# A change to a kernel

A Trainium2 kernel in raw Bass. Each change is traced through the code before it is run; then its result is given, and at the end why.

## The inputs

From the reference program:

~~~python
kernel_name = 'mk_adaln_d1_jaxref_r8_2598e1'
~~~

The reference program's inputs, by name, type and shape:

~~~text
L0_attn_x: float32 [16, 256, 256]
L0_attn_w0: float32 [2, 128, 128]
L0_attn_w1: float32 [2, 128, 128]
L0_attn_w2: float32 [2, 128, 128]
L0_attn_W_qkv: float32 [256, 768]
L0_attn_W_lr: float32 [256, 6]
L0_attn_b_lr: float32 [6]
L0_attn_W_proj: float32 [256, 256]
L0_attn_onorm_w: float32 [128]
L0_ffn_gate_w: float32 [64, 256]
L0_ffn_w_gate: float32 [64, 176, 256]
L0_ffn_w_up: float32 [64, 176, 256]
L0_ffn_w_down: float32 [64, 256, 176]
L0_ffn_sh_gate: float32 [352, 256]
L0_ffn_sh_up: float32 [352, 256]
L0_ffn_sh_down: float32 [256, 352]
L0_c: float32 [16, 256]
L0_wmod: float32 [256, 1536]
~~~

## The kernel

This version passes the check below. Parts that the changes do not touch are left out, as marked.

~~~python
from contextlib import ExitStack
import numpy as np
import concourse.bass as bass
from concourse import mybir
F32 = mybir.dt.float32
BF16 = mybir.dt.bfloat16
I32 = mybir.dt.int32
ACT = mybir.ActivationFunctionType
ALU = mybir.AluOpType
AX_X = mybir.AxisListType.X
P = 128
B, L, D = 16, 256, 256
H, HD = 2, 128
KD = D // P
N = B * L
UPB = L // P
NLR = 3 * H
CH = 64
NC = L // CH
BG = 4
NG = B // BG
E, TOPK = 64, 6
F, FS = 176, 352
CAP = 2 * ((N * TOPK + E - 1) // E)
CT = CAP // P
TT = N // P
# ... lines 27 to 32 stand in the diff
FIRST = 4
LATE = 2
ROW = D + 8
ZR = CT // 2
ROWS_KEPT = 10
# ... lines 38 to 48 left out
class PhaseSems:
    def __init__(self, nc):
        self.nc, self.taken = nc, []
    def __enter__(self):
        return self
# ... lines 54 to 59 stand in the diff
            self.nc.all_engine_barrier(sem_only=True)
class Sig:
    def __init__(self, sems, name, per, step=1, ahead=False):
        self.sem = sems.take(name)
        self.per, self.step, self.off = per, step, per if ahead else 0
# ... lines 65 to 83 left out
def make_identity(nc, pool, ident, done, value=1.0):
    pool.memset(ident, 0.0).then_inc(done, 1)
    pool.wait_ge(done, 1)
    pool.affine_select(out=ident, in_=ident, compare_op=ALU.not_equal, fill=value, base=0,
                       pattern=[[-1, P]], channel_multiplier=1).then_inc(done, 1)
def phase_qkv(nc, T, first, firstT, wproj, onorm, wgate):
    NX, NY = 5, 3
    NQ = 3 * D + NLR
    with ExitStack() as ctx:
        sems = ctx.enter_context(PhaseSems(nc))
        def sb(name, shape, dt=F32):
            return ctx.enter_context(nc.sbuf_tensor("q_" + name, shape, dt))
        def ps(name, shape, dt=F32):
            return ctx.enter_context(nc.psum_tensor("q_" + name, shape, dt))
        ident = sb("ident", [P, P])
# ... lines 99 to 117 left out
        low = sb("low", [P, TT, NLR])
        lr = sb("lr", [P, TT, NLR])
        tT = sb("tT", [P, 2, 3 * H, UPB, P])
        half = sb("half", [P, UPB, 4])
# ... lines 122 to 125 left out
        wload, id_done, consts, c_in, m_in, n_in, c_silu, m_made, m_kept, n_made, n_kept, n_out = (sems.take("q_" + n) for n in (
            "wload", "ident", "consts", "c_in", "m_in", "n_in", "c_silu", "m_made", "m_kept", "n_made", "n_kept", "n_out"))
        neg_d, exp_d, ln_d, lr_d, lr_out, first_in = (sems.take("q_" + n) for n in ("neg", "exp", "ln", "lr", "lr_out", "first_in"))
        x_in = [sems.take(f"q_x_in{i}") for i in range(NX)]
        kv_out = [sems.take(f"q_kv_out{i}") for i in range(NY)]
        t_out = [sems.take(f"q_t_out{i}") for i in range(2)]
        stat_d, aggr_d, var_d, root_d, xn_d = (sems.take("q_" + n) for n in ("stat", "aggr", "var", "root", "xn"))
        turned_h, kept_h, made_q, silu_d, zl_d = (sems.take("q_" + n) for n in ("th", "kh", "mq", "silu", "zl"))
        sq_d, sum_d, norm_d, eps_d, inv_d, scaled, turned_y, kept_y = (sems.take("q_" + n) for n in (
# ... lines 135 to 141 left out
        def _(sp):
# ... lines 143 to 146 left out
            def store_kv(b):
                sp.wait_ge(scaled, (b + 1) * UPB)
                rows = slice(b * L, (b + 1) * L)
# ... lines 150 to 155 left out
            def load_first(n):
                dst, key = (first, "") if n < 6 else (firstT, "T")
                w, b2 = n % 6 // 2, n % 2
                sp.dma_start(dst[:, w, 2 * b2:2 * b2 + 2, :], T[("w0", "w2", "w1")[w] + key].rearrange("h p n -> p h n")).then_inc(first_in, 16)
# ... lines 160 to 172 left out
            for s in steps:
# ... lines 174 to 185 left out
                if s == 11:
                    sp.dma_start(wproj[:, :, :], T["wproj"].rearrange("(k p) n -> p k n", p=P)).then_inc(first_in, 16)
                    sp.dma_start(onorm[:, :], T["onorm"].rearrange("(p a) -> p a", a=1)).then_inc(first_in, 16)
                    sp.dma_start(wgate[:, :, :], T["gateT"].rearrange("(k p) n -> p k n", p=P)).then_inc(first_in, 16)
# ... lines 190 to 200 left out
        def _(pool):
            make_identity(nc, pool, ident[:, :], id_done)
            pool.memset(half[:, :, :], 0.5).then_inc(consts, 1)
            pool.memset(mhalf[:, :], -0.5).then_inc(consts, 1)
            pool.wait_ge(consts, 2)
            for s in steps:
                if real(s - 2):
                    pool.wait_ge(sum_d, (s - 1) * UPB)
                    pool.tensor_tensor(nrm[:, :, :], ssum[:, :, :], half[:, :, :], ALU.pow).then_inc(norm_d, 1)
# ... lines 210 to 317 left out
        def _(v):
# ... lines 319 to 357 left out
                def step(ins):
                    ins.then_inc(n_kept, 1)
                    done[0] += 1
                    v.wait_ge(n_kept, done[0])
# ... lines 362 to 397 left out
            v.scalar_tensor_tensor(out=lr[:, :, :], in0=zl[:, :, :], scalar=0.0, in1=low[:, :, :],
                                   op0=ALU.max, op1=ALU.add).then_inc(lr_d, 1)
# ... lines 400 to 452 left out
def phase_fast_weights(nc, T, z, key, keys, mask, run, identf, ones, low, rows, dest, first, firstT, wproj, onorm, wgate):
# ... lines 454 to 457 left out
    LOTS, Q = 3, 4
    W0, W2, W1 = range(LOTS)
    M = LOTS * Q
    ITS = NG * NC
    RR = ROWS_KEPT
# ... lines 463 to 465 left out
    with ExitStack() as ctx:
        sems = ctx.enter_context(PhaseSems(nc))
        def sb(name, shape, dt=F32):
            return ctx.enter_context(nc.sbuf_tensor("f_" + name, shape, dt))
        def sig(name, per, step=1):
            return [Sig(sems, f"f_{name}{x}", per, step) for x in range(2)]
# ... lines 472 to 477 left out
        half = sb("half", [P, M])
# ... lines 479 to 517 left out
        consts, initn, firstsq, cleared, carrier = (sems.take("f_" + n) for n in (
# ... lines 519 to 538 left out
        filled, cleared_y, w_scaled, tables = (sems.take("f_side_" + n) for n in (
            "filled", "cleared_y", "w_scaled", "tables"))
        x_in = [sems.take(f"f_x_in{i}") for i in range(4)]
# ... lines 542 to 548 stand in the diff
            "oeps", "xeps", "x1", "norm", "rows", "pick", "place"))
        X1, NORM, ROWS, PICK, PLACE = 2, 2, 2, 6, 5
        block = ctx.enter_context(nc.Block(no_gpsimd_drain=True))
        qkvT = T["qkvT"].rearrange("j d (g x s c t) -> x j d g s c t", g=NG, x=2, s=2, c=NC)
        kvv = T["kv"].rearrange("(g x s c t) n -> x s g c t n", g=NG, x=2, s=2, c=NC)
        lrv = T["lr"].rearrange("(h t) (g x s u) n -> x s g u h t n", t=CH, g=NG, x=2, s=2)
# ... lines 555 to 557 left out
        CLEARS = N * TOPK // (P * ZR)
# ... lines 559 to 576 left out
        def _(sp):
            def load_kv(x, it):
# ... lines 579 to 584 left out
                if it or x:
                    for s2 in range(2):
                        rows = slice(CH * s2, CH * s2 + CH)
                        sp.dma_start(kv[rows, x, :], kvv[x, s2, g, c, :, :]).then_inc(k_in[x].sem, 16)
                        sp.dma_start(lr[rows, x, :], lrv[x, s2, g, c // 2, c % 2, :, :]).then_inc(k_in[x].sem, 16)
# ... lines 590 to 595 left out
            def load_x(i):
# ... lines 597 to 599 left out
                for s2 in range(2):
                    sp.dma_start(xin[CH * s2:CH * s2 + CH, i % 4, :], xv[i % 2, s2, g, c, :, :]).then_inc(x_in[i % 4], 16)
            def load_mod(x, g):
                if g >= 1:
                    sp.wait_ge(rows_d, ROWS * (g * 2 * NC + x - 1))
                for s2 in range(2):
                    sp.dma_start(md[CH * s2:CH * s2 + CH, x, :, :].rearrange("p j n -> p (j n)"),
                                 mv[x, s2, g:g + 1, 0:3, :].rearrange("a j n -> a (j n)").broadcast_to([CH, 3 * D])).then_inc(md_in[x], 16)
            def store_x1(i):
                sp.wait_ge(x1_d, X1 * (i + 1))
                sp.dma_start(T["xh"][i // 2, :, i % 2, 0, :], x1[:, i % 4, :]).then_inc(x1_out[i % 4], 16)
            def store_h(i):
                sp.wait_ge(kept_x, i + 1)
                sp.dma_start(T["xh"][i // 2, :, i % 2, 1, :], h2T[:, i % 4, :, :].rearrange("p k t -> p (k t)")).then_inc(h_out[i % 4], 16)
            def fill(e):
# ... lines 615 to 647 left out
        def _(pe):
            freed = [None, None]
            def spare_bank(b, sem, value):
                if freed[b] is not None:
                    pe.wait_ge(*freed[b])
                freed[b] = (sem, value)
# ... lines 654 to 677 left out
            def grad(x, m, b2, h):
                rows, cols = slice(CH * b2, CH * b2 + CH), slice(h * HD, (h + 1) * HD)
# ... lines 680 to 931 left out
        def _(v):
# ... lines 933 to 1034 left out
            def gate_x(x, it, b):
# ... lines 1036 to 1046 left out
                v.tensor_tensor(x1[:, i % 4, :], pg[:, :], xin[:, i % 4, :], ALU.add).then_inc(x1_d, 1)
# ... lines 1048 to 1055 left out
            def rows_x(x, it):
# ... lines 1057 to 1063 left out
                if i >= RR:
                    v.wait_ge(rows_out[i % RR // 2], 16 * TOPK * 2 * (i // RR))
                    v.wait_ge(turned_x, i - RR + 1)
                v.scalar_tensor_tensor(out=rows[:, i % RR, 0:D], in0=hm[:, :], scalar=roots[:, x, 2:3], in1=md[:, x, 1, :],
                                       op0=ALU.mult, op1=ALU.add).then_inc(rows_d, 1)
            def pick(x, it):
# ... lines 1070 to 1077 left out
                v.tensor_scalar(near[:, x, 0:TOPK], top[:, x, 0:TOPK], top[:, x, 0:1], LEAST, ALU.subtract, ALU.max).then_inc(pick_d, 1)
# ... lines 1079 to 1085 left out
                v.tensor_scalar(mask[:, i, :], marked[:, x, 0:E], 1.5, None, ALU.is_gt).then_inc(pick_d, 1)
                v.wait_ge(pick_d, PICK * (i + 1) - 1)
                v.wait_ge(pick_d, PICK * (i))
                v.tensor_tensor(run[:, i + 1, :], run[:, i, :], mask[:, i, :], ALU.add).then_inc(pick_d, 1)
            def place(x, it):
                i = tile_of(x, it)
                v.wait_ge(kept_l, i + 2)
                v.scalar_tensor_tensor(out=key[:, i, :], in0=lz[:, (i + 1) % 2, E:2 * E], scalar=float(KEEP), in1=ebase[:, :],
                                       op0=ALU.min, op1=ALU.add).then_inc(place_d, 1)
                v.wait_ge(place_d, PLACE * (i + 1) - 4)
                v.tensor_tensor(key[:, i, :], key[:, i, :], mask[:, i, :], ALU.mult).then_inc(place_d, 1)
                v.wait_ge(place_d, PLACE * (i + 1) - 3)
                v.max(keys[:, i, :], key[:, i, :]).then_inc(place_d, 1)
                v.wait_ge(place_d, PLACE * (i + 1) - 2)
                v.tensor_scalar(dest[:, i, :], keys[:, i, :], -1.0, None, ALU.add).then_inc(place_d, 1)
                if i == 0:
                    v.wait_ge(w_scaled, KD + 1)
                v.tensor_tensor(rows[:, i % RR, D:ROW], keys[:, i, :], code[:, i, :], ALU.add).then_inc(place_d, 1)
# ... lines 1104 to 1110 left out
        def _(pool):
            pool.memset(blank[:, :, :], 0.0).then_inc(tables, 1)
            pool.memset(half[:, :], 0.5).then_inc(consts, 1)
            for n, (dst, value) in enumerate(((identb, 1.0), (identf, 1.0), (beta_i, BETA), (gamma_l, GAMMA_L))):
                pool.memset(dst[:, :], 0.0).then_inc(cleared, 1)
                pool.wait_ge(cleared, n + 1)
                pool.affine_select(out=dst[:, :], in_=dst[:, :], compare_op=ALU.not_equal, fill=value, base=0,
                                   pattern=[[-1, P]], channel_multiplier=1).then_inc(consts, 1)
            pool.memset(gamma_r[:, :, :], 0.0).then_inc(cleared, 1)
            pool.wait_ge(cleared, 5)
            pool.affine_select(out=gamma_r[:, :, :], in_=gamma_r[:, :, :], compare_op=ALU.not_equal, fill=GAMMA_R, base=0,
                               pattern=[[0, Q], [-1, P]], channel_multiplier=1).then_inc(consts, 1)
            pool.memset(mhalf[:, :], -0.5).then_inc(tables, 1)
            pool.memset(ones[:, :], 1.0).then_inc(tables, 1)
            pool.memset(low[:, :], 1.0).then_inc(tables, 1)
            pool.memset(run[:, 0, :], 0.0).then_inc(tables, 1)
            pool.memset(z[:, :, E:EP], MARK).then_inc(tables, 1)
            pool.memset(near[:, :, TOPK:8], MARK).then_inc(tables, 1)
# ... lines 1129 to 1131 left out
            pool.memset(later[CH:P, :], float((L - CH) * TOPK)).then_inc(cleared, 1)
            pool.wait_ge(tables, 7)
            pool.wait_ge(cleared, 8)
            pool.affine_select(out=low[:, :], in_=low[:, :], compare_op=ALU.is_gt, fill=0.0, base=0,
                               pattern=[[1, P]], channel_multiplier=-1).then_inc(cleared, 1)
# ... lines 1137 to 1143 left out
            pool.tensor_tensor(wn0[:, :], wss[:, 0, :], half[:, :], ALU.pow).then_inc(initn, 1)
            def root_o(x, it):
# ... lines 1146 to 1149 left out
                pool.tensor_scalar(vary[:, x, 0:2], oss[:, x, :], HD * 1e-5, None, ALU.add).then_inc(oeps_d, 1)
                pool.wait_ge(oeps_d, i + 1)
                pool.tensor_tensor(roots[:, x, 0:2], vary[:, x, 0:2], mhalf[:, :], ALU.pow).then_inc(root_o_d, 1)
            def root_x(x, it):
# ... lines 1154 to 1157 left out
                pool.tensor_scalar(vary[:, x, 2:3], aggr[:, x, 1:2], 1e-5, None, ALU.add).then_inc(xeps_d, 1)
                pool.wait_ge(xeps_d, i + 1)
                pool.tensor_tensor(roots[:, x, 2:3], vary[:, x, 2:3], mhalf[:, 0:1], ALU.pow).then_inc(root_x_d, 1)
            def send(x, it, part):
                lo, hi = quota[2 * it + x]
                parts = [lo + (hi - lo) * n // 6 for n in (0, 1, 5, 6)]
                for j in range(parts[part], parts[part + 1]):
# ... lines 1165 to 1170 left out
                    pool.indirect_dma_start(out=T["buf"], out_offset=bass.IndirectOffsetOnAxis(dest[:, i, k:k + 1], 0),
                                            in_=rows[:, i % RR, :], in_offset=None).then_inc(rows_out[i % RR // 2], 16)
            def root(x, it):
                pool.wait_ge(ssd[x].sem, ssd[x].at(it, 1))
                pool.tensor_tensor(nb[:, x, :], ssb[:, x, :], half[:, :], ALU.pow).then_inc(n1[x].sem, 1)
            def row_root(x, it, m):
                cols = slice(m * Q, (m + 1) * Q)
                pool.wait_ge(wssd[x].sem, wssd[x].at(it, m + 1))
                pool.tensor_tensor(wnr[:, x, cols], wss[:, x, cols], half[:, 0:Q], ALU.pow).then_inc(wn1[x].sem, 1)
# ... lines 1180 to 1183 left out
            quota, sent = {}, 0
            for h in range(2 * (ITS + 6)):
                more = max(0, min(TOPK * (h - 6) - 1, TOPK * (TT - LATE)) - sent)
# ... lines 1187 to 1194 stand in the diff
    down = wexp[0:FH, :, UP:WROW].rearrange("p b (k n) -> p b k n", k=2)
    for c, key in enumerate(("wgT", "wuT")):
        sp.dma_start(up[:, bass.ds(buf, 1), :, c * F:(c + 1) * F].rearrange("p b k n -> p (b k) n"),
                     T[key].rearrange("e (k p) n -> e p k n", p=P)
                     [bass.ds(ex, 1), :, :, :].rearrange("e p k n -> (e p) k n")).then_inc(done, 16)
# ... lines 1200 to 1210 stand in the diff
        eidx = sb("eidx", [P, E])
        count = sb("count", [P, 2])
        counts = sb("counts", [P, P], BF16)
        upto = sb("upto", [P, 2 * E], BF16)
# ... lines 1215 to 1218 left out
        early = sb("early", [P, P], BF16)
        same = sb("same", [P, P], BF16)
        cross = sb("cross", [P, P], BF16)
# ... lines 1222 to 1233 left out
        outside = sb("outside", [P, 2, NT])
# ... lines 1235 to 1238 left out
        psE = ctx.enter_context(nc.psum_tensor("t_psE", [P, 512], F32))
        psT = ctx.enter_context(nc.psum_tensor("t_psT", [P, 512], F32))
        psL = ctx.enter_context(nc.psum_tensor("t_psL", [P, 2, NP], F32))
# ... lines 1242 to 1248 stand in the diff
        def _(v):
            n = [0]
            def step(ins, name=None):
                ins.then_inc(s_v, 1)
                n[0] += 1
                if name:
# ... lines 1255 to 1260 stand in the diff
            v.wait_ge(s_count, 1)
            step(v.tensor_scalar(whole[0:E, :], psN[0:E, 0:1], float(KEEP), float(RT - 1), ALU.min, ALU.add))
            step(v.tensor_scalar(total[:, :], psN[:, P:P + E], float(KEEP), None, ALU.min))
            settle()
            step(v.tensor_scalar(whole[0:E, :], whole[0:E, :], RT.bit_length() - 1, None, ALU.logical_shift_right))
            settle()
            step(v.tensor_scalar(count[0:E, 0:1], whole[0:E, :], 1.0, None, ALU.max))
# ... lines 1268 to 1281 stand in the diff
            v.wait_ge(s_end, 1)
            step(v.tensor_copy(end[:, :], psE[:, 0:2 * E]))
            settle()
            for c in range(TC):
                step(v.scalar_tensor_tensor(out=ended[:, 0, c, :], in0=end[:, 0:E], scalar=tcol[:, c:c + 1], in1=ones[:, 0:E],
# ... lines 1287 to 1289 left out
            settle()
# ... lines 1291 to 1294 left out
            settle()
            step(v.tensor_scalar(col[:, 1, :], step_no[:, :], float(RT), None, ALU.mult))
            step(v.tensor_scalar(back[:, :], step_no[:, :], 1.0, None, ALU.min))
            step(v.tensor_scalar(col[:, 4, :], col[:, 0, :], float(E - 1), 1.0, ALU.min, ALU.add))
            settle()
            step(v.tensor_tensor(left[:, :], left[:, :], col[:, 1, :], ALU.subtract))
            settle()
            step(v.tensor_scalar(left[:, :], left[:, :], 0.0, float(RT), ALU.max, ALU.min))
            settle()
# ... lines 1304 to 1331 left out
            step(v.tensor_scalar(outside[:, 1, :], psL[:, 1, 0:NT], lane[:, 0:1], BIG, ALU.is_le, ALU.mult))
            settle()
            step(v.tensor_tensor(beyond[:, :], outside[:, 0, :], outside[:, 1, :], ALU.max))
            for g in range(NG):
                v.wait_ge(s_rank, g + 1)
                step(v.tensor_scalar(valid[:, g * 2 * NC:(g + 1) * 2 * NC, :].rearrange("p (c x) e -> p x c e", x=2),
                                     psV[:, g, :].rearrange("p (x c e) -> p x c e", x=2, c=NC), float(CAP), None, ALU.is_lt))
            settle()
# ... lines 1340 to 1346 left out
        def _(sp):
            for ex in range(FIRST):
                load_expert(sp, T, wexp, ex, ex, s_w)
            sp.wait_ge(s_w, 48 * FIRST)
        @block.tensor
# ... lines 1352 to 1358 stand in the diff
            for c in range(TC):
                dst = psV[0:1, 2, c * P:(c + 1) * P]
                pe.matmul(dst, colb[:, 0, c:c + 1], perm_s[:, :], start=True, stop=False)
# ... lines 1362 to 1366 left out
            def table(a, n):
                return cols[:, a:a + n, :, :].rearrange("p a c j -> p (a c j)")
            pe.matmul(psT[:, 0:NP], same_s[:, :], table(0, 1), start=True, stop=False)
# ... lines 1370 to 1376 stand in the diff
                    dst = psV[:, g, x * NC * E:(x + 1) * NC * E].rearrange("p (c e) -> p c e", c=NC)
                    mine = mask[:, g * 2 * NC + x:g * 2 * NC + x + 2 * NC - 1:2, :]
                    pe.matmul(dst, early[:, :], mine, start=True, stop=False)
                    pe.matmul(dst[:, 1:NC, :], same[:, :], upto_c[:, 2 * g + x, 1:NC, :], start=False, stop=False)
                    pe.matmul(dst, cross[:, :], all_c[:, 2 * g + x, :].unsqueeze(1).broadcast_to([P, NC, E]), start=False, stop=False)
                    mm = pe.matmul(dst, ones[:, :], ahead[:, 2 * g + x, :].unsqueeze(1).broadcast_to([P, NC, E]), start=False, stop=True)
                mm.then_inc(s_rank, 1)
        @block.gpsimd
# ... lines 1385 to 1425 stand in the diff
        sems = ctx.enter_context(PhaseSems(nc))
        def sb(name, shape, dt=F32):
            return ctx.enter_context(nc.sbuf_tensor("e_" + name, shape, dt))
        def ps(name, shape, dt=F32):
            return ctx.enter_context(nc.psum_tensor("e_" + name, shape, dt))
        xg = [sb(f"xg{i}", [P, ROW]) for i in range(GB)]
# ... lines 1432 to 1445 stand in the diff
        ring = wexp[:, :, :].rearrange("p b n -> p (b n)")
        psX = ps("psX", [P, 2, 512])
        psGU = ps("psGU", [P, 2, 512])
        psH = ps("psH", [P, 2, 512])
        psD = ps("psD", [P, 2, 512])
        carrier, a_carrier, w_in, ready, present, up_kept, down_kept, rank_d, mine_d, goes_d = (sems.take("e_" + n) for n in (
            "carrier", "a_carrier", "w_in", "ready", "present", "up_kept", "down_kept", "rank", "mine", "goes"))
# ... lines 1453 to 1459 stand in the diff
        block = ctx.enter_context(nc.Block(no_gpsimd_drain=True))
        def numbers(engine, table, lo, hi, n):
            _, values = nc.values_load_multi_w_load_instructions(
# ... lines 1463 to 1466 left out
        def real(n, lag):
            return 0 <= n - lag < NT
        @block.sync
        def _(sp):
# ... lines 1471 to 1473 left out
            for ex in range(FIRST, NB):
                load_expert(sp, T, wexp, ex, ex, w_in)
                sp.wait_ge(w_in, (ex - FIRST + 1) * 48)
                sp.sem_inc(ready, 1)
            def load_pair(q):
                sp.dma_start(xh[:, q, :, :, :].rearrange("p t a d -> p (t a d)"),
                             T["xh"][q, :, :, :, :].rearrange("p t a d -> p (t a d)")).then_inc(next_in, 16)
            PER = (E - NB) // (XR - 2)
            for q in range(XR - 2):
                with sp.Fori(NB + q * PER, NB + (q + 1) * PER) as ex:
                    sp.wait_ge(dp, sp.value_load(freed[0:1, bass.ds(ex, 1)], min_val=1, max_val=TILES_AHEAD + NT))
# ... lines 1485 to 1491 left out
            sp.dma_start(wdn[0:TAIL, KS - 1, :], T["sdT"][(KS - 1) * P:FS, :]).then_inc(next_in, 16)
# ... lines 1493 to 1496 left out
        def _(pool):
            pool.iota(rank[:, :], pattern=[[1, TOPK]], base=1, channel_multiplier=0,
                      allow_small_or_imprecise_dtypes=True).then_inc(rank_d, 1)
            def has_come(m):
                pool.wait_ge(ready, pool.value_load(need[0:1, 2 * m + 1:2 * m + 2], min_val=1, max_val=E))
# ... lines 1502 to 1504 left out
            for n in range(NT):
# ... lines 1506 to 1510 left out
                pool.indirect_dma_start(out=T["y"], out_offset=bass.IndirectOffsetOnAxis(goes[:, n:n + 1], 0),
                                        in_=eo[:, n % OB, :], in_offset=None,
                                        bounds_check=N * TOPK - 1, oob_is_err=False).then_inc(out[n % OB], 16)
        @block.tensor
        def _(pe):
# ... lines 1516 to 1536 left out
            def turn_h(n):
# ... lines 1538 to 1540 left out
                pe.transpose(psH[0:FH, n % 2, P:2 * P], hh[:, n % 2, FH:F], ident[:, :]).then_inc(hp, 1)
# ... lines 1542 to 1564 left out
        def _(act):
# ... lines 1566 to 1574 left out
            def keep_out(n):
                act.wait_ge(dp, thru(n))
                if n >= OB:
                    act.wait_ge(out[n % OB], n // OB * 16)
                act.activation(eo[:, n % OB, :], psD[:, n % 2, 0:D], ACT.Copy).then_inc(eod, 1)
            rows, experts = {}, {}
# ... lines 1581 to 1606 left out
            for n in range(-4, NT + 2, 2):
# ... lines 1608 to 1628 left out
                    keep_out(n - 1)
                if real(n, -4):
                    keep_x(n + 4)
# ... lines 1632 to 1639 stand in the diff
                v.sem_inc(s, TILES_AHEAD)
            def weights(n):
                part, tiles = n // 4, slice(n % 4 * 8, n % 4 * 8 + 8)
                pt, wt = p[:, tiles, 0:E], mask[:, tiles, :]
                if part == 0:
                    v.tensor_reduce(tot[:, tiles], pt, AX_X, ALU.add).then_inc(tot_d, 1)
# ... lines 1646 to 1648 left out
                elif part == 2:
                    v.wait_ge(chosen_d, n - 7)
                    v.tensor_reduce(den[:, tiles], pt, AX_X, ALU.add).then_inc(sum_d, 1)
                elif n == 12:
                    v.wait_ge(sum_d, 4)
                    v.scalar_tensor_tensor(out=den[:, :], in0=tot[:, :], scalar=1e-20, in1=den[:, :], op0=ALU.mult, op1=ALU.add).then_inc(den_d, 1)
# ... lines 1655 to 1657 left out
                elif part == 4:
                    v.wait_ge(den_d, 2)
                    v.tensor_tensor(pt, pt, valid[:, tiles, :], ALU.mult).then_inc(valid_d, 1)
# ... lines 1661 to 1673 left out
            def weigh(n):
                if n < WEIGHTS:
                    weights(n)
                if WEIGHTS <= n < WEIGHTS + TT * TOPK:
# ... lines 1678 to 1683 left out
                    v.scalar_tensor_tensor(out=picked[:, m % 2, :], in0=key[:, t, :], scalar=keys[:, t, k:k + 1], in1=p[:, t, 0:E],
                                           op0=ALU.is_equal, op1=ALU.mult, accum_out=wk[:, k, t:t + 1]).then_inc(weighed, 1)
# ... lines 1686 to 1689 left out
            def leave(n):
                v.wait_ge(mine_d, n + 1)
                v.tensor_scalar(goes[:, n:n + 1], xg[n % GB][:, ROW - 1:ROW], mine[:, n % 2:n % 2 + 1], beyond[:, n:n + 1],
                                ALU.add, ALU.max).then_inc(goes_d, 1)
# ... lines 1694 to 1700 left out
            for n in range(-4, NT + 2, 2):
# ... lines 1702 to 1714 left out
                if real(n, 0):
                    hidden(n + 1)
                    experts.update(numbers(mybir.EngineType.DVE, need, 1, E, n))
# ... lines 1718 to 1727 stand in the diff
            return ctx.enter_context(nc.psum_tensor("c_" + name, shape, dt))
        g = sb("g", [P, GR, TOPK, D])
        gb = sb("gb", [P, 2, 2, D])
# ... lines 1731 to 1733 left out
        acc = sb("acc", [P, 3, TOPK, D])
# ... lines 1735 to 1740 left out
        made_gu, silu_d, hs_d, turned, kept, made_d, weighed, gate_d, summed = (sems.take("c_" + n) for n in (
            "gu", "silu", "hs", "turned", "kept", "made", "weighed", "gate", "summed"))
        g_in = [sems.take(f"c_g_in{i}") for i in range(GR)]
        gb_in = [sems.take(f"c_gb_in{i}") for i in range(4)]
        out = [sems.take(f"c_out{i}") for i in range(4)]
        block = ctx.enter_context(nc.Block(no_gpsimd_drain=True))
        yv = T["y"].rearrange("(g x s c t k) d -> x s g c t (k d)", g=NG, x=2, s=2, c=NC, k=TOPK)
        ov = T["out"].rearrange("(g x s) (c t) d -> x s g c t d", x=2, s=2, c=NC)
        mv = T["mod"].rearrange("(g x s) j n -> x s g j n", x=2, s=2)
        def halves():
            return ((0, slice(0, CH)), (1, slice(CH, P)))
# ... lines 1752 to 1754 left out
        def _(sp):
            def load_gb(x, grp):
                if grp >= 2:
                    sp.wait_ge(gate_d, (grp - 1) * 2 * NC - 1 + x)
                for s2, rows in halves():
                    sp.dma_start(gb[rows, x, grp % 2, :], mv[x, s2, grp:grp + 1, 3, :].broadcast_to([CH, D])).then_inc(gb_in[2 * x + grp % 2], 16)
            def load(t):
                x, grp, c = t % 2, t // (2 * NC), t // 2 % NC
                if t >= GR:
                    sp.wait_ge(weighed, (t - GR + 1) * TOPK)
                for s2, rows in halves():
# ... lines 1766 to 1771 stand in the diff
                sp.wait_ge(out[i], 32 * (TT // 4))
        @block.tensor
        def _(pe):
            def gate_up(t):
                if t >= 2:
                    pe.wait_ge(hs_d, t - 1)
                for ps_, lo in ((psG, 0), (psU, FS)):
                    for k in range(KD):
                        mm = pe.matmul(ps_[:, t % 2, 0:FS], xh[:, t // 2, t % 2, 1, k * P:(k + 1) * P], wsh[:, k, lo:lo + FS], start=(k == 0), stop=(k == KD - 1))
                mm.then_inc(made_gu, 1)
            def turn(t):
                pe.wait_ge(hs_d, t + 1)
                if t >= 2:
                    pe.wait_ge(kept, t - 1)
                for k in range(KS):
                    n = P if k < KS - 1 else TAIL
                    mm = pe.transpose(psT[0:n, t % 2, k * P:(k + 1) * P], hs[:, t % 2, k * P:k * P + n], ident[:, :])
                mm.then_inc(turned, 1)
            def down(t):
                pe.wait_ge(kept, t + 1)
                if t >= 2:
                    pe.wait_ge(weighed, (t - 2) * TOPK + 1)
# ... lines 1794 to 1805 left out
        def _(act):
# ... lines 1807 to 1811 left out
            def keep(t):
# ... lines 1813 to 1816 left out
                act.activation(hsT[0:TAIL, t % 2, KS - 1, :], psT[0:TAIL, t % 2, (KS - 1) * P:KS * P], ACT.Copy).then_inc(kept, 1)
            def store(t):
                act.wait_ge(summed, t + 1)
                for s2, rows in halves():
                    act.dma_start(ov[t % 2, s2, t // (2 * NC), t // 2 % NC, :, :], y[rows, t % 4, :]).then_inc(out[t % 4], 16)
# ... lines 1822 to 1829 left out
        def _(v):
# ... lines 1831 to 1835 left out
            def weigh(t, k):
# ... lines 1837 to 1842 left out
                else:
                    v.wait_ge(weighed, t * TOPK + k)
                    before = acc[:, t % 3, k - 1, :]
                v.scalar_tensor_tensor(out=acc[:, t % 3, k, :], in0=g[:, t % GR, k, :], scalar=wk[:, k, t:t + 1], in1=before,
                                       op0=ALU.mult, op1=ALU.add).then_inc(weighed, 1)
# ... lines 1848 to 1854 left out
        def _(pool):
            for t in range(TT):
                x, grp = t % 2, t // (2 * NC)
                pool.wait_ge(weighed, (t + 1) * TOPK)
# ... lines 1859 to 1861 left out
                pool.tensor_tensor(gated[:, t % 2, :], acc[:, t % 3, TOPK - 1, :], gb[:, x, grp % 2, :], ALU.mult).then_inc(gate_d, 1)
# ... lines 1863 to 1865 left out
                pool.tensor_tensor(y[:, t % 4, :], gated[:, t % 2, :], xh[:, t // 2, t % 2, 0, :], ALU.add).then_inc(summed, 1)
SCRATCH_KIND = "Internal"
def scratch_shapes():
    return {"mod": (B, 4, D), "kv": (N, 2 * D), "lr": (P, TT, NLR), "qkvT": (3 * H, HD, N),
            "xh": (TT // 2, P, 2, 2, D), "buf": (BUF_ROWS, ROW), "y": (N * TOPK, D)}
def program(nc, T):
    with ExitStack() as ctx:
        def kept(name, shape, dt=F32):
            return ctx.enter_context(nc.sbuf_tensor(name, shape, dt))
        first = kept("first", [P, 3, 4, P])
        firstT = kept("firstT", [P, 3, 4, P])
        wproj = kept("wproj", [P, KD, D])
        onorm = kept("onorm", [P, 1])
        wgate = kept("wgate", [P, KD, E])
        phase_qkv(nc, T, first, firstT, wproj, onorm, wgate)
        z = kept("z", [P, TT, E + 2])
        key = kept("key", [P, TT, E])
        keys = kept("keys", [P, TT, 8])
        mask = kept("mask", [P, TT, E], BF16)
        run = kept("run", [P, TT + 1, E], BF16)
        ident = kept("ident", [P, P])
        ones = kept("ones", [P, P], BF16)
# ... lines 1888 to 1894 stand in the diff
        beyond = kept("beyond", [P, NT])
        need = kept("need", [1, 2 * NT], I32)
        first_row = kept("first_row", [1, 2 * NT], I32)
        freed = kept("freed", [1, E], I32)
# ... lines 1899 to 1908 stand in the diff
        ("wproj", "L0_attn_W_proj", None), ("onorm", "L0_attn_onorm_w", None),
        ("gateT", "L0_ffn_gate_w", (1, 0)), ("wgT", "L0_ffn_w_gate", (0, 2, 1)), ("wuT", "L0_ffn_w_up", (0, 2, 1)),
        ("wdT", "L0_ffn_w_down", (0, 2, 1)), ("sgT", "L0_ffn_sh_gate", (1, 0)), ("suT", "L0_ffn_sh_up", (1, 0)),
        ("sdT", "L0_ffn_sh_down", (1, 0)), ("cT", "L0_c", (1, 0)), ("wmod", "L0_wmod", None)]
def kernel(**inputs):
# ... lines 1914 to 1919 left out
    for key, name, perm in _INS:
        a = _np.asarray(inputs[name])
        a = _np.ascontiguousarray(a if perm is None else _np.transpose(a, perm))
        arrays[f"in_{key}"] = a
        tensors[key] = nc.dram_tensor(f"in_{key}", a.shape, _mybir.dt.from_np(a.dtype), kind="ExternalInput").ap()
    for key, shape in scratch_shapes().items():
        tensors[key] = nc.dram_tensor(f"scratch_{key}", shape, F32, kind=SCRATCH_KIND).ap()
    tensors["out"] = nc.dram_tensor("out_0_dram", (B, L, D), F32, kind="ExternalOutput").ap()
# ... lines 1928 to 1930 left out
~~~

## The check

Each version is built for the chip and then run in the instruction-level simulator with its race detector on. The run must end, and the outputs must be finite and agree with the reference within bounds. A version can fail by a data race, a semaphore race, a deadlock, NaN or inf, wrong values, a read of memory that it has not written, or a refusal by the build. The simulator fills memory that was never written with NaN and refuses most reads of bytes that still belong to an earlier tile. The race detector takes semaphore waits and drains, with what follows from them, as order. Queue order serves between TensorE's matmuls and transposes, except in the row-tile case below; on another engine it does not order a compute instruction's write after an earlier compute instruction's read, whatever the distance. It also counts as data races, when nothing orders them, two engines on one PSUM bank and 32-partition quadrant, reads included; two matmuls from different row tiles of one tiling mode into one bank and quadrant; and two Pool instructions in which different Q7 cores both read or both write the same 16 partitions, the cores being counted from each operand's start partition. A wait on an engine's compute instruction covers its earlier compute instructions. Most reads of SBUF or PSUM bytes last written under another tensor's name are refused, padding included.

## Change 1, to the kernel above

~~~diff
--- before.py
+++ after.py
@@ -27,6 +27,7 @@
 RT = P // 2
 NT = -(-((N * TOPK + E * (RT - 1)) // RT) // 16) * 8
 WRING = 8
+OB = 4
 UP = 2 * F * KD
 WROW = UP + 2 * D
 IN_RANGE = "route clips the table's entries to these bounds"
@@ -54,6 +55,8 @@
     def take(self, name):
         self.taken.append(self.nc.alloc_semaphore(name))
         return self.taken[-1]
+    def adopt(self, open_ones):
+        self.taken.extend(open_ones)
     def __exit__(self, *failed):
         if not failed[0]:
             self.nc.clear_and_free_semaphores(self.taken)
@@ -542,7 +545,7 @@
         md_in = [sems.take(f"f_md_in{i}") for i in range(2)]
         x1_out = [sems.take(f"f_x1_out{i}") for i in range(4)]
         h_out = [sems.take(f"f_h_out{i}") for i in range(4)]
-        rows_out = [sems.take(f"f_rows_out{i}") for i in range(RR // 2)]
+        rows_out = [nc.alloc_semaphore(f"f_rows_out{i}") for i in range(RR // 2)]
         osq_d, on_d, kept_o, kept_x, kept_l, turned_o, made_p, turned_x, made_l, root_o_d, root_x_d = (sems.take("f_side_" + n) for n in (
             "osq", "on", "kept_o", "kept_x", "kept_l", "turned_o", "made_p", "turned_x", "made_l", "root_o", "root_x"))
         oeps_d, xeps_d, x1_d, norm_d, rows_d, pick_d, place_d = (sems.take("f_side_" + n) for n in (
@@ -1187,8 +1190,7 @@
                 quota[h], sent = (sent, sent + more), sent + more
             in_order(POOL_ORDER, {
                 "root_o": root_o, "root_x": root_x, "send": send,"root": root, "row_root": row_root, "renorm": renorm})
-            for i in range(RR // 2):
-                pool.wait_ge(rows_out[i], 16 * TOPK * len([j for j in range(TT - LATE) if j % RR // 2 == i]))
+    return rows_out
 def load_expert(sp, T, wexp, ex, buf, done):
     FH = F // 2
     up = wexp[:, :, 0:UP].rearrange("p b (k n) -> p b k n", k=KD)
@@ -1200,11 +1202,12 @@
     sp.dma_start(down[:, bass.ds(buf, 1), :, :].rearrange("p b k n -> p (b k) n"),
                  T["wdT"].rearrange("e (k p) n -> e p k n", p=FH)
                  [bass.ds(ex, 1), :, :, :].rearrange("e p k n -> (e p) k n")).then_inc(done, 16)
-def phase_route(nc, T, ident, z, mask, run, ones, low, valid, slot, beyond, need, first_row, freed, wexp, rows, dest):
+def phase_route(nc, T, ident, z, mask, run, ones, low, valid, slot, beyond, need, first_row, freed, wexp, rows, dest, rows_out):
     TC = -(-NT // RT)
     NP = TC * RT
     with ExitStack() as ctx:
         sems = ctx.enter_context(PhaseSems(nc))
+        sems.adopt(rows_out)
         def sb(name, shape, dt=F32):
             return ctx.enter_context(nc.sbuf_tensor("t_" + name, shape, dt))
         whole = sb("whole", [P, 1], I32)
@@ -1242,7 +1245,6 @@
         psV = ctx.enter_context(nc.psum_tensor("t_psV", [P, 4, 512], F32))
         s_pool, s_count, s_end, s_row, s_left, s_v, s_exp, s_rank, s_w, s_sent = (sems.take("t_" + n) for n in (
             "pool", "count", "end", "row", "left", "v", "exp", "rank", "w", "sent"))
-        s_half = sems.take("t_half")
         block = ctx.enter_context(nc.Block(no_gpsimd_drain=True))
         marks = {}
         @block.vector
@@ -1255,6 +1257,8 @@
                     marks[name] = n[0]
             def settle():
                 v.wait_ge(s_v, n[0])
+            step(v.tensor_tensor(upto[0:E, 0:E], low[0:E, 0:E], ident[0:E, 0:E], ALU.add))
+            step(v.tensor_copy(upto[0:E, E:2 * E], ident[0:E, 0:E]))
             step(v.memset(freed[:, 0:WRING], TILES_AHEAD))
             step(v.tensor_tensor(pairs[:, :], ident[:, 0:RT], ident[:, RT:P], ALU.add))
             step(v.tensor_copy(perm[:, :].rearrange("p (j h) -> p j h", h=2), ident[:, :].rearrange("p (h j) -> p j h", h=2)))
@@ -1268,14 +1272,22 @@
             settle()
             step(v.tensor_scalar(counts[0:E, :], ones[0:E, :], count[0:E, 0:1], None, ALU.mult), "counts")
             step(v.tensor_scalar(perm_s[:, :], perm[:, :], float(STRETCH), None, ALU.mult))
+            step(v.memset(same[:, :], 0.0))
+            step(v.memset(cross[:, :], 0.0))
+            step(v.tensor_copy(early[:, :], low[:, :]))
+            settle()
+            for h in range(2):
+                half = slice(h * CH, (h + 1) * CH)
+                step(v.memset(same[half, half], 1.0))
+            step(v.memset(cross[0:CH, CH:P], 1.0))
+            step(v.memset(early[0:CH, CH:P], 0.0))
             tiles = mask[:, :, :].rearrange("p (g c x) e -> p g x c e", g=NG, x=2)
             earlier = upto_c[:, :, :, :].rearrange("p (g x) c e -> p g x c e", x=2)
             for g in range(NG):
                 step(v.tensor_copy(earlier[:, g, :, 1, :], tiles[:, g, :, 0, :]))
-            v.wait_ge(s_pool, 8)
+            v.wait_ge(s_pool, 3)
             step(v.tensor_scalar(tcol[RT:P, :], tcol[RT:P, :], float(1 - P), None, ALU.add))
             step(v.tensor_scalar(lane[RT:P, :], lane[RT:P, :], -float(RT), None, ALU.add))
-            v.wait_ge(s_half, 2)
             step(v.tensor_scalar(same_s[:, :], same[:, :], float(STRETCH), None, ALU.mult))
             settle()
             step(v.tensor_scalar(minus[:, :], lane[:, 0:1], -1.0, None, ALU.mult))
@@ -1352,7 +1364,6 @@
         def _(pe):
             pe.matmul(psN[0:E, 0:1], run[:, TT, :], ones[:, 0:1], start=True, stop=True)
             pe.matmul(psN[:, P:P + E], ones[:, :], run[:, TT, :], start=True, stop=True).then_inc(s_count, 1)
-            pe.wait_ge(s_pool, 5)
             pe.wait_ge(s_v, marks["counts"])
             pe.matmul(psE[:, 0:2 * E], counts[0:E, :], upto[0:E, :], start=True, stop=True).then_inc(s_end, 1)
             pe.wait_ge(s_v, marks["colb"])
@@ -1370,7 +1381,6 @@
             pe.matmul(psT[:, 0:NP], same[:, :], table(1, 1), start=False, stop=False)
             pe.matmul(psT[:, 0:NP], same[:, :], table(2, 1), start=False, stop=True)
             pe.matmul(psL[:, :, :].rearrange("p a n -> p (a n)"), same[:, :], table(2, 2), start=True, stop=True).then_inc(s_left, 1)
-            pe.wait_ge(s_half, 5)
             pe.wait_ge(s_v, marks["ahead"])
             for g in range(NG):
                 for x in range(2):
@@ -1385,41 +1395,21 @@
         def _(pool):
             pool.iota(eidx[:, :], pattern=[[1, E]], base=0, channel_multiplier=0,
                       allow_small_or_imprecise_dtypes=True).then_inc(s_pool, 1)
-            pool.memset(upto[:, 0:E], 1.0).then_inc(s_pool, 1)
-            pool.memset(upto[:, E:2 * E], 0.0).then_inc(s_pool, 1)
-            pool.wait_ge(s_pool, 3)
-            pool.affine_select(out=upto[:, 0:E], in_=upto[:, 0:E], compare_op=ALU.is_gt, fill=0.0, base=1,
-                               pattern=[[1, E]], channel_multiplier=-1).then_inc(s_pool, 1)
-            pool.affine_select(out=upto[:, E:2 * E], in_=upto[:, E:2 * E], compare_op=ALU.not_equal, fill=1.0, base=0,
-                               pattern=[[-1, E]], channel_multiplier=1).then_inc(s_pool, 1)
             pool.iota(tcol[:, :], pattern=[[P, TC]], base=0, channel_multiplier=2,
                       allow_small_or_imprecise_dtypes=True).then_inc(s_pool, 1)
             pool.iota(lane[:, :], pattern=[[1, 2]], base=0, channel_multiplier=1,
                       allow_small_or_imprecise_dtypes=True).then_inc(s_pool, 1)
-            pool.memset(same[:, :], 0.0).then_inc(s_pool, 1)
-            pool.memset(cross[:, :], 0.0).then_inc(s_pool, 1)
-            pool.wait_ge(s_pool, 9)
-            for h in range(2):
-                half = slice(h * CH, (h + 1) * CH)
-                if h:
-                    pool.wait_ge(s_half, h)
-                pool.memset(same[half, half], 1.0).then_inc(s_half, 1)
-            pool.wait_ge(s_half, 2)
-            pool.memset(cross[0:CH, CH:P], 1.0).then_inc(s_half, 1)
-            pool.wait_ge(s_half, 3)
-            pool.tensor_copy(early[:, :], low[:, :]).then_inc(s_half, 1)
-            pool.wait_ge(s_half, 4)
-            pool.memset(early[0:CH, CH:P], 0.0).then_inc(s_half, 1)
             for i in range(TT - LATE, TT):
                 for k in range(TOPK):
                     pool.indirect_dma_start(out=T["buf"], out_offset=bass.IndirectOffsetOnAxis(dest[:, i, k:k + 1], 0),
                                             in_=rows[:, i % ROWS_KEPT, :], in_offset=None).then_inc(s_sent, 16)
             pool.wait_ge(s_sent, 16 * TOPK * LATE)
-def phase_experts(nc, T, ident, slot, beyond, need, first_row, freed, p, mask, valid, key, keys, wk, wexp, wsh, wdn, xh):
+            for i in range(ROWS_KEPT // 2):
+                pool.wait_ge(rows_out[i], 16 * TOPK * len([j for j in range(TT - LATE) if j % ROWS_KEPT // 2 == i]))
+def phase_experts(nc, T, ident, slot, beyond, need, first_row, freed, p, mask, valid, key, keys, wk, wexp, wsh, wdn, xh, eo, goes):
     NB = WRING
     FH = F // 2
     GB = 8
-    OB = 4
     SEEN = 6
     WEIGHTS = 28
     with ExitStack() as ctx:
@@ -1432,14 +1422,12 @@
         rank = sb("rank", [P, TOPK])
         ranked = sb("ranked", [P, 2, TOPK])
         mine = sb("mine", [P, 2])
-        goes = sb("goes", [P, NT], I32)
         tot = sb("tot", [P, TT])
         den = sb("den", [P, TT])
         xT = sb("xT", [P, 4, KD, P])
         sgm = sb("sgm", [P, 2, F])
         hh = sb("hh", [P, 2, F])
         hT = sb("hT", [P, 2, 2, P])
-        eo = sb("eo", [P, OB, D])
         picked = sb("picked", [P, 2, E])
         up2 = sb("up2", [P, 2, UP])
         down2 = sb("down2", [FH, 2, 2 * D])
@@ -1453,7 +1441,7 @@
         tot_d, chosen_d, sum_d, den_d, valid_d, weight_d = (sems.take("e_" + n) for n in (
             "tot", "chosen", "sum", "den", "valid", "weight"))
         gi = [sems.take(f"e_gi{i}") for i in range(GB)]
-        out = [sems.take(f"e_out{i}") for i in range(OB)]
+        out = [nc.alloc_semaphore(f"e_out{i}") for i in range(OB)]
         xp, xd, gup, sgd, hd, hp, htd, dp, eod = (sems.take("e_" + n) for n in (
             "xp", "x", "gup", "sg", "h", "hp", "ht", "dp", "eo"))
         weighed, next_in = sems.take("e_weighed"), sems.take("e_next_in")
@@ -1632,8 +1620,6 @@
                     keep_x(n + 5)
                 if real(n, -8):
                     load_x(n + 9, 1)
-            for b in range(OB):
-                act.wait_ge(out[b], 16 * (NT // OB))
         @block.vector
         def _(v):
             for s in (hd, htd):
@@ -1718,10 +1704,12 @@
                     keep_down(n)
                     keep_down(n + 1)
             v.wait_ge(weighed, TT * TOPK)
-def phase_combine(nc, T, ident, wk, wsh, wdn, xh):
+    return out
+def phase_combine(nc, T, ident, wk, wsh, wdn, xh, placed):
     GR = 5
     with ExitStack() as ctx:
         sems = ctx.enter_context(PhaseSems(nc))
+        sems.adopt(placed)
         def sb(name, shape, dt=F32):
             return ctx.enter_context(nc.sbuf_tensor("c_" + name, shape, dt))
         def ps(name, shape, dt=F32):
@@ -1766,6 +1754,8 @@
                     sp.dma_start(g[rows, t % GR, :, :].rearrange("p k d -> p (k d)"), yv[x, s2, grp, c, :, :]).then_inc(g_in[t % GR], 16)
                 if t % (2 * NC) < 2:
                     load_gb(x, grp)
+            for s in placed:
+                sp.wait_ge(s, 16 * (NT // OB))
             for t in range(TT):
                 load(t)
             for i in range(4):
@@ -1888,7 +1878,7 @@
         low = kept("low", [P, P], BF16)
         rows = kept("rows", [P, ROWS_KEPT, ROW])
         dest = kept("dest", [P, TT, 8], I32)
-        phase_fast_weights(nc, T, z, key, keys, mask, run, ident, ones, low, rows, dest, first, firstT, wproj, onorm, wgate)
+        rows_out = phase_fast_weights(nc, T, z, key, keys, mask, run, ident, ones, low, rows, dest, first, firstT, wproj, onorm, wgate)
         valid = kept("valid", [P, TT, E], BF16)
         wk = kept("wk", [P, TOPK, TT])
         slot = kept("slot", [P, NT])
@@ -1899,10 +1889,13 @@
         wsh = kept("wsh", [P, KD, 2 * FS])
         wdn = kept("wdn", [P, KS, D])
         xh = kept("xh", [P, XR, 2, 2, D])
+        eo = kept("eo", [P, OB, D])
+        goes = kept("goes", [P, NT], I32)
         with nc.sbuf_tensor("wexp", [P, WRING, WROW], F32) as wexp:
-            phase_route(nc, T, ident, z, mask, run, ones, low, valid, slot, beyond, need, first_row, freed, wexp, rows, dest)
-            phase_experts(nc, T, ident, slot, beyond, need, first_row, freed, z, mask, valid, key, keys, wk, wexp, wsh, wdn, xh)
-        phase_combine(nc, T, ident, wk, wsh, wdn, xh)
+            phase_route(nc, T, ident, z, mask, run, ones, low, valid, slot, beyond, need, first_row, freed, wexp, rows, dest, rows_out)
+            placed = phase_experts(nc, T, ident, slot, beyond, need, first_row, freed, z, mask, valid, key, keys, wk, wexp, wsh, wdn, xh,
+                                   eo, goes)
+        phase_combine(nc, T, ident, wk, wsh, wdn, xh, placed)
 _INS = [("x", "L0_attn_x", None), ("w0", "L0_attn_w0", None), ("w1", "L0_attn_w1", None), ("w2", "L0_attn_w2", None),
         ("w0T", "L0_attn_w0", (0, 2, 1)), ("w1T", "L0_attn_w1", (0, 2, 1)), ("w2T", "L0_attn_w2", (0, 2, 1)),
         ("wqkv", "L0_attn_W_qkv", None), ("wlr", "L0_attn_W_lr", None), ("blr", "L0_attn_b_lr", None),
~~~

### Trace

1. The hunks in order.
 - `OB = 4` becomes a module constant, and the local one in `phase_experts` goes.
 - `PhaseSems.adopt` extends `taken` with semaphores allocated elsewhere.
 - `rows_out` (5 semaphores) comes from `nc.alloc_semaphore`. Its final Pool waits leave `phase_fast_weights`, which now returns it.
 - `phase_route` takes and adopts `rows_out`, and `s_half` is gone.
 - Vector now writes `upto`, `same`, `cross` and `early`. The Vector wait on `s_pool` goes from 8 to 3, and its `s_half` wait is dropped.
 - TensorE drops its waits on `s_pool` 5 and `s_half` 5.
 - Pool keeps three iotas and the late sends, then waits on `rows_out`.
 - `eo` and `goes` become kept tensors. `out` is allocated with `nc.alloc_semaphore`, its final ScalarE waits go, and it is returned as `placed`.
 - `phase_combine` adopts `placed`, and SP waits on it before the loads.

2. `rows_out` counts. TT = 4096/128 = 32 and LATE = 2, so the fast phase sends tiles 0 to 29, six DMAs each. `i % RR // 2` is (i % 10)//2: index 0 takes tiles 0, 1, 10, 11, 20, 21 and index 4 takes 8, 9, 18, 19, 28, 29. Each semaphore ends at 16*6*6 = 576. The route phase's `16 * TOPK * len([j for j in range(TT - LATE) if j % ROWS_KEPT // 2 == i])` is 576 as well. The late sends increment `s_sent`, not `rows_out`, so the wait is met by exactly the intended increments.

3. Could sends still in flight after the fast phase read reused bytes? They read `rows[:, i % RR, :]` and `dest[:, i, k:k + 1]`, both kept by `program`. No printed line of the route phase writes either. The DMAs write `T["buf"]`, which the experts gather later, and Pool's 576 waits stand before the end of the route block. Late sends may now be in flight beside earlier ones, but sends of different tiles already overlap inside the fast phase, and they are aimed at the slots in `dest`. The clear of `rows_out` happens in route's exit, after those waits. Closed by `pool.wait_ge(rows_out[i], ...)`.

4. `upto` values. `low` is 1 where j - p > 0 (`is_gt`, base 0, pattern [1, P], multiplier -1). Adding `ident` gives 1 where j >= p, which is the old select with base 1. The second half is the identity. Only `upto[0:E, :]` is read, in `pe.matmul(psE[:, 0:2 * E], counts[0:E, :], upto[0:E, :], ...)`, and only rows 0:E are written. The operands mix BF16 and F32, each converted on load, and both start at partition 0. The output is SBUF BF16. TensorE waits on `marks["counts"]`, a later Vector step than both writes, so this order holds.

5. `s_pool` counts. The new increments are eidx 1, tcol 2, lane 3. The Vector wait on 3 precedes the first printed changes of `tcol` and `lane`. TensorE's wait of 5 is removed. Elided lines might name `s_pool`, but none is printed with a value above 3, so no deadlock follows from what is printed.

6. `same`, `cross` and `early`, first part. Vector issues memset `same` 0, memset `cross` 0, copy `early` from `low`, then `settle()`. That waits `s_v` up to `n[0]`, so the next writes over the same bytes are ordered. Then come `same[0:64, 0:64]` and `same[64:128, 64:128]` with 1.0, `cross[0:64, 64:128]` with 1.0 and `early[0:64, 64:128]` with 0.0. The values equal those Pool used to make. Start partitions 0 and 64 are legal.

7. Second part: what orders the two ones blocks of `same` before Vector's own read of them? The lines after are, in order: four `tensor_copy(earlier[:, g, :, 1, :], ...)`, `v.wait_ge(s_pool, 3)`, the `tcol` step, the `lane` step, then `step(v.tensor_scalar(same_s[:, :], same[:, :], float(STRETCH), None, ALU.mult))`, then `settle()`. This whole stretch lies inside one hunk, so no elided line sits there. Let n be the `s_v` count at the last settle. The ones blocks are steps n+1 and n+2, `cross` n+3, `early` n+4, the copies n+5 to n+8, `tcol` n+9, `lane` n+10 and `same_s` n+11. No wait on `s_v` for n+1 or n+2 comes before n+11.

8. Does the `s_pool` wait give that order indirectly? Pool increments it after three iotas that wait for nothing from this Vector block, so 3 says nothing of n+1 or n+2. The old code had Pool write the blocks and Vector wait on `s_half` 2, exactly their two completions. That wait went with the block, and the settle above it covers only the zero fill.

9. Can queue order stand in? The Trainium skill's Vector page says the per-instruction DRAIN is not a data-visibility fence and that a same-engine read after write needs a semaphore. It also reports that one intervening Vector instruction removed the stale reads measured on the chip, and here eight stand between. The chip would therefore probably read right values. The check's detector, however, counts waits and drains as order and, between compute instructions, grants queue order only to TensorE's matmuls and transposes, except in the row-tile case. Under that rule `same[0:64, 0:64]` and `same[64:128, 64:128]`, written at n+1 and n+2 and read at n+11, are unordered on every schedule. The `settle()` after `same_s` is too late.

10. TensorE's reads of these tables. `early`, `same` and `cross` in the rank loop come after `pe.wait_ge(s_v, marks["ahead"])`. The exact place of that mark is elided, but `ahead` is also the last operand of that loop. The `same` matmuls into psT need `cols`, whose steps follow the settle. No further fault is shown here.

11. Experts into combine. NT = 28*8 = 224, so each `out[b]` gets 56 DMAs, 896 in all, and `sp.wait_ge(s, 16 * (NT // OB))` is 896. SP issues that before `load(0)` reads `T["y"]`. In-flight scatters read `eo` and `goes`, now kept, so combine's tensors cannot land on them. The reuse guard `act.wait_ge(out[n % OB], n // OB * 16)` is unchanged. Clearing is left to combine's exit, after SP's wait.

12. Space. `eo` is 4*256*4 = 4096 B and `goes` 896 B per partition. Experts' own sum is unchanged but for placement. Combine runs after `wexp` (8*1216*4 = 38,912 B) is released. The totals cannot be formed, and the growth is small.

13. Weighing. The semaphore hand-overs and the kept tensors close by their counts. The one fault found is the missing wait between Vector's writes of the ones blocks in `same` and Vector's read of `same` for `same_s`; it does not depend on timing. The values would probably be right, so the forecast is a reported data race in the route phase. The remaining doubt is whether the detector excuses a read so many Vector instructions behind its write.

Verdict before the run: it fails with a data race (chance of passing: 23 in 100).

### Result

The version failed with a data race.

~~~text
RaceCondition: Single-core race (core 0)
READ(t_same) without proper synchronization with prior op WRITE(t_same) which is DVE instruction #2101, but this READ is only synchronized with DVE instructions through #2100.
Prior Instruction I-18572 : DVE Memset wait:S[t_v]>=14 out=[dt.bfloat16@t_same_set:[[128, 64], [1, 64]]] mode=Const constant=16256  update:S[t_v]++1
Current Instruction I-18583 : DVE TensorScalarPtr out=[dt.bfloat16@t_same_s_set:[[128, 128], [1, 128]]] in=[dt.bfloat16@t_same_set:[[128, 128], [1, 128]], 1920] op0=AluOpType.mult reverse0=False op1=AluOpType.bypass reverse1=False apply_transpose=False is_tensor_scalar_addr=False is_scalar_tensor_tensor=False is_tensor_tensor_scan=False negate_second_output=False  update:S[t_v]++1
~~~

## Trying a fix

Step 7 found this fault. The write in the message is I-18572, the Vector memset of a ones block of `same`, instruction #2101; the read is I-18583, the `same_s` step, which is synchronized only through #2100. A repair must put a wait on `s_v` for both ones blocks before that read.

~~~diff
--- before.py
+++ after.py
@@ -1289,4 +1289,5 @@
             step(v.tensor_scalar(tcol[RT:P, :], tcol[RT:P, :], float(1 - P), None, ALU.add))
             step(v.tensor_scalar(lane[RT:P, :], lane[RT:P, :], -float(RT), None, ALU.add))
+            settle()
             step(v.tensor_scalar(same_s[:, :], same[:, :], float(STRETCH), None, ALU.mult))
             settle()
~~~

The added `settle()` makes Vector wait until `s_v` reaches the count of every earlier step, both ones blocks included, before `same_s` reads `same`. It waits only on Vector steps already issued, so it adds no deadlock and changes no count or mark. What remains is a second fault hidden behind the first: in the elided route lines, in the sends left in flight across the phases, or in the handover of `placed`, where the printed counts do fit. Chance of passing: 80 in 100.

The patched version passed the check.

The run confirms that the wait cures the fault for the check and that no second fault lay behind it; the patched version was not run on a chip. The try's "A repair must put a wait on `s_v`" is too narrow, since the check also takes drains as order. The patch keeps the whole change; `same_s` now also waits for `cross`, `early`, the copies, `tcol` and `lane`. The later `settle()` stays, though `lane` before `minus` no longer needs it.

## Why change 1 failed

The deciding rule is the check's: between Vector instructions, only waits and drains, with what follows from them, count as order. Before the change Pool wrote these blocks, and `v.wait_ge(s_half, 2)` covered them.

A chip is probably unharmed: the Vector page reports that one intervening instruction removed the stale reads. By its model the `tcol` step, whose output starts at partition 64 (`RT`) after outputs at 0, is held until earlier Vector instructions finish.

On a chip. Only the checker objects to this; by the code and the pages no harm to the result on a chip follows (not run).

The trace in hindsight. The forecast before the run of change 1 was right. Steps 7 to 9 decided it, and their counts hold. Step 9 could have added the held `tcol` step as a further reason why the chip probably reads right values. Step 10 rested partly on the unseen place of `marks["ahead"]`, and step 5 on unseen lines that might name `s_pool`. The pass of the patched version settles both for the check, and likewise the hand-over of `rows_out` and `placed`. The failure settles the doubt about distance: the detector does not excuse a read so many Vector instructions behind its write.

To carry over. When set-up writes move from Pool to Vector and their semaphore wait is deleted, check that every later Vector read of those tables follows a wait or a drain that covers the writes, since a wait for Pool's remaining work does not by itself cover them.
